# Path choice deferred past the main group loop, and a shorter divide chain in the per-group and per-bank combine steps

A Trainium2 kernel in raw Bass, reviewed for correctness before it was run.

## The reference

~~~python
import numpy as np
import jax
import jax.numpy as jnp
def _softmax(x, axis=-1):
    return jax.nn.softmax(x, axis=axis)
def _gelu(x):
    return jax.nn.gelu(x, approximate=True)
def _silu(x):
    return jax.nn.silu(x)
def _sigmoid(x):
    return jax.nn.sigmoid(x)
def _layernorm(x, axis=-1, eps=1e-05):
    m = jnp.mean(x, axis=axis, keepdims=True)
    v = jnp.var(x, axis=axis, keepdims=True)
    return (x - m) / jnp.sqrt(v + eps)
def _scatter_add(tgt, idx, src, axis=0):
    return tgt.at[idx].add(src)
def _segment_sum(src, seg, n):
    return jax.ops.segment_sum(src, seg, n)
kernel_name = 'mk_adj_preln_d1_adj_r2_0b76ef'
def setup_inputs(seed: int=0):
    np.random.seed(seed)
    _w = jnp.asarray
    def _rec_inputs():
        import jax
        import jax.numpy as jnp
        _gk = jax.random.key(seed)
        x = -0.0005207 + 1.001 * jax.random.normal(jax.random.fold_in(_gk, 1), (4096, 128), jnp.float32)
        _w = (1.0 + jnp.arange(4096, dtype=jnp.float32)) ** (-0.5)
        _w = _w / _w.mean()
        _pij = jnp.clip(0.00195312 * _w[:, None] * _w[None, :], 0.0, 1.0)
        _a = jax.random.uniform(jax.random.fold_in(_gk, 2), (4096, 4096)) < _pij
        adj = _a.astype(jnp.int32)
        return (x, adj)
    x, adj = _rec_inputs()
    def _L0_gnn_setup():
        import jax, jax.numpy as jnp
        import numpy as np
        N, IN_DIM, OUT_DIM = (4096, 128, 128)
        NEG_INF = -1000000000.0
        key = jax.random.key(seed)
        k1, k2, k3, k4 = jax.random.split(key, 4)
        X = jax.random.normal(k1, (N, IN_DIM), dtype=jnp.float32)
        A = jax.random.randint(k2, (N, N), 0, 2).astype(jnp.int32)
        W_fc = jax.random.normal(k3, (IN_DIM, OUT_DIM), dtype=jnp.float32) * (1.0 / np.sqrt(IN_DIM))
        b_fc = jnp.zeros((OUT_DIM,), dtype=jnp.float32)
        w_att = jax.random.normal(k4, (2 * OUT_DIM,), dtype=jnp.float32) * (1.0 / np.sqrt(2 * OUT_DIM))
        b_att = jnp.zeros((), dtype=jnp.float32)
        return {'X': X, 'A': A, 'W_fc': W_fc, 'b_fc': b_fc, 'w_att': w_att, 'b_att': b_att}
    _L0_gnn_all = _L0_gnn_setup()
    _L0_gnn_in = {k: v for k, v in _L0_gnn_all.items() if k in ('W_fc', 'b_fc', 'w_att', 'b_att')}
    del _L0_gnn_all
    return {'x': x, 'adj': adj, 'L0_gnn_W_fc': _L0_gnn_in['W_fc'], 'L0_gnn_b_fc': _L0_gnn_in['b_fc'], 'L0_gnn_w_att': _L0_gnn_in['w_att'], 'L0_gnn_b_att': _L0_gnn_in['b_att']}
def reference(x, adj, L0_gnn_W_fc, L0_gnn_b_fc, L0_gnn_w_att, L0_gnn_b_att):
    import jax
    import jax.numpy as jnp
    def _L0_gnn_ref(X, A, W_fc, b_fc, w_att, b_att):
        import jax, jax.numpy as jnp
        import numpy as np
        N, IN_DIM, OUT_DIM = (4096, 128, 128)
        NEG_INF = -1000000000.0
        H = X @ W_fc + b_fc
        d = H.shape[1]
        s_src = H @ w_att[:d]
        s_dst = H @ w_att[d:]
        scores = s_src[:, None] + s_dst[None, :] + b_att
        scores = jnp.where(A > 0, scores, jnp.float32(NEG_INF))
        alpha = jax.nn.softmax(scores, axis=1)
        return alpha @ H
    h = jnp.maximum(_layernorm(x, axis=-1), 0.0)
    x = x + _L0_gnn_ref(h, adj, L0_gnn_W_fc, L0_gnn_b_fc, L0_gnn_w_att, L0_gnn_b_att)
    return x
_drawn_inputs = setup_inputs
def setup_inputs(seed=0):
    import zlib
    import numpy as np
    out = dict(_drawn_inputs(seed))
    spreads = {'L0_gnn_b_fc': (0.0, 0.1)}
    factors = {}
    for name, (base, spread) in spreads.items():
        noise = np.random.default_rng([zlib.crc32(name.encode()), seed]).standard_normal(out[name].shape)
        drawn = base * np.exp(spread * noise) if base else spread * noise
        out[name] = jnp.asarray(drawn.astype(out[name].dtype))
    for name, factor in factors.items():
        out[name] = (out[name] * factor).astype(out[name].dtype)
    return out
~~~

## The kernel before

This version passed the check below.

~~~python
from contextlib import ExitStack
import concourse.bass as bass
from concourse import mybir
P = 128
ALU = mybir.AluOpType
ACT = mybir.ActivationFunctionType
BF16 = mybir.dt.bfloat16
F32 = mybir.dt.float32
I32 = mybir.dt.int32
AX_X = mybir.AxisListType.X
RMAX = bass.bass_isa.ReduceOp.max
RADD = bass.bass_isa.ReduceOp.add
SUB = 4
NEG_INF = -1.0e9
EPS = 1.0e-5
MAX_SPREAD = 40.0
LOWEST_SCORE = -9.0e8
def gnn_kernel(nc, x, adj_t, adj, w_fc, w_fc_t, b_fc, w_att, a_att, b_att, out):
    N, D = x.shape
    T = N // P
    GROUPS, CHUNKS = adj_t.shape[0], adj_t.shape[1]
    Q = T // CHUNKS
    XP = T // Q
    QUICK = 2
    UNITS = [(0, 1), (1, 2), (2, 4)] + [(t, t + Q) for t in range(Q, T, Q)]
    E = D + 2
    GP = D + 1
    GC = 3 * GP
    assert D == P and GROUPS * SUB == T and XP == CHUNKS
    with ExitStack() as ctx:
        def sb(name, shape, dt):
            return ctx.enter_context(nc.sbuf_tensor(name, shape, dt))
        def sem(name):
            return ctx.enter_context(nc.semaphore(name))
        adj_int = sb("adj_int", [P, CHUNKS, SUB, Q * P], I32)
        mask = sb("mask", [P, CHUNKS, SUB, Q * P], BF16)
        G_rows = sb("G", [P, T, GC + 1], BF16)
        G = G_rows[:, :, 0:GC].rearrange("p t (k e) -> p t k e", k=3)
        xs = sb("xs", [P, T, D], F32)
        HS = sb("HS", [P, T, E], F32)
        xc = sb("xc", [P, 2, Q, D], F32)
        hT = sb("hT", [P, 2, Q, P], F32)
        rest = sb("rest", [P, 2, Q, D], F32)
        evac_rows = sb("evac", [P, SUB, GC], F32)
        evac = evac_rows[:].rearrange("p s (k e) -> p s k e", k=3)
        num = sb("num", [P, SUB, D], F32)
        w_ext = sb("w_ext", [P, E], F32)
        w_t = sb("w_t", [P, D], F32)
        a_sb = sb("a_sb", [P, 2], F32)
        b_row = sb("b_row", [P, D], F32)
        ident = sb("ident", [P, P], F32)
        neg1 = sb("neg1", [1, P], F32)
        meanH = sb("meanH", [P, D], F32)
        part = sb("part", [P, Q, D], F32)
        prod = sb("prod", [P, Q, D], F32)
        stats = sb("stats", [P, T, 6], F32)
        mean = sb("mean", [P, T], F32)
        dm = sb("dm", [P, T], F32)
        var = sb("var", [P, T], F32)
        rstd = sb("rstd", [P, T], F32)
        nhalf = sb("nhalf", [P, T], F32)
        rsq = sb("rsq", [P, T], F32)
        seed = sb("seed", [P, T], I32)
        d0 = sb("d0", [P, T], F32)
        wt = sb("wt", [P, T], F32)
        wrest = sb("wrest", [P, T], F32)
        wr = sb("wr", [P, T], F32)
        dmx = sb("dmx", [P, 1], F32)
        dtop = sb("dtop", [1, 1], F32)
        negD = sb("negD", [P, 1], F32)
        den = sb("den", [P, SUB], F32)
        emp = sb("emp", [P, SUB], F32)
        rden = sb("rden", [P, SUB], F32)
        sneg = sb("sneg", [P, 2], F32)
        snegr = sb("snegr", [P, 2], F32)
        a_row = sb("a_row", [P, 2, D], F32)
        ab = sb("ab", [P, 2, D], F32)
        ba = sb("ba", [P, 2], F32)
        batt = sb("batt", [P, 1], F32)
        s_full = sb("s_full", [P, T], F32)
        low = sb("low", [P, 2], F32)
        flag = sb("flag", [P, 1], I32)
        wide = adj_int[:].rearrange("p c s n -> p (c s n)").rearrange("p (b j) -> p b j", b=4)
        gen_adj = wide[:, 0, :]
        gen_d = wide[:, 1, :].bitcast(F32)
        gen_s = wide[:, 2, :].bitcast(F32)
        gen_p = wide[:, 3, :].bitcast(F32)
        gen_H = mask[:].rearrange("p c s n -> p (c s n)").bitcast(F32)[:, 0:T * D].rearrange("p (t d) -> p t d", t=T)
        d_full = sb("d_full", [P, T], F32)
        gen_x = sb("gen_x", [P, D], F32)
        gen_nmax = sb("gen_nmax", [P, 1], F32)
        gen_den = sb("gen_den", [P, 1], F32)
        gen_rden = sb("gen_rden", [P, 1], F32)
        d_line = nc.dram_tensor("d_line", [P, T], F32)
        bank = ctx.enter_context(nc.psum_tensor("bank", [P, 8, 512], F32))
        ps_T = [bank[:, i, :] for i in range(2)]
        ps_H = [bank[:, 2 + 2 * i:4 + 2 * i, 0:2 * E] for i in range(2)]
        ps_gen = bank[:, 2, 0:D]
        ps_wa = bank[:, 6, 0:2]
        ps_dmx = bank[0:1, 6, 128:256]
        ps_negD = bank[:, 7, 0:1]
        s_w = sem("s_w")
        s_b = sem("s_b")
        s_x = [sem(f"s_x{k}") for k in range(XP)]
        s_adj = [sem(f"s_adj{c}") for c in range(CHUNKS)]
        s_last = [sem(f"s_last{s}") for s in range(SUB)]
        s_id0 = sem("s_id0")
        s_id = sem("s_id")
        s_wa = sem("s_wa")
        s_wext = sem("s_wext")
        s_dve = sem("s_dve")
        s_stats = sem("s_stats")
        s_xc = sem("s_xc")
        s_xc_last = sem("s_xc_last")
        s_T = sem("s_T")
        s_hT = sem("s_hT")
        s_H = sem("s_H")
        s_HS = sem("s_HS")
        s_dmx = sem("s_dmx")
        s_dmxT = sem("s_dmxT")
        s_dtop = sem("s_dtop")
        s_psD = sem("s_psD")
        s_negD = sem("s_negD")
        s_wt = sem("s_wt")
        s_wr = sem("s_wr")
        s_wparts = sem("s_wparts")
        s_g1 = sem("s_g1")
        s_rest = sem("s_rest")
        s_g2 = sem("s_g2")
        s_g3 = sem("s_g3")
        s_quick = sem("s_quick")
        s_mask = sem("s_mask")
        s_chunk = sem("s_chunk")
        s_evac = sem("s_evac")
        s_comb = sem("s_comb")
        s_res = sem("s_res")
        s_mean = sem("s_mean")
        s_meanH = sem("s_meanH")
        s_pool = sem("s_pool")
        s_xb = sem("s_xb")
        s_out = sem("s_out")
        s_ab = sem("s_ab")
        s_sneg = sem("s_sneg")
        s_snegr = sem("s_snegr")
        s_flag = sem("s_flag")
        g_d = sem("g_d")
        g_dline = sem("g_dline")
        g_dB = sem("g_dB")
        g_row = sem("g_row")
        g_read = sem("g_read")
        g_dve = sem("g_dve")
        g_score = sem("g_score")
        g_prob = sem("g_prob")
        g_T = sem("g_T")
        g_pT = sem("g_pT")
        g_mm = sem("g_mm")
        g_res = sem("g_res")
        g_out = sem("g_out")
        x_v = x.rearrange("(p t) d -> p t d", p=P)
        out_v = out.rearrange("(p t) d -> p t d", p=P)
        adj_v = adj.rearrange("(p t) j -> p t j", p=P)
        block = ctx.enter_context(nc.Block())
        @block.sync
        def _(sp):
            for k in range(XP):
                sp.dma_start(xs[:, k * Q:(k + 1) * Q, :], x_v[:, k * Q:(k + 1) * Q, :]).then_inc(s_x[k], 16)
                if k == 0:
                    sp.dma_start(w_t[:], w_fc_t).then_inc(s_w, 16)
                    sp.dma_start(a_sb[:], a_att).then_inc(s_w, 16)
                    sp.dma_start(w_ext[:, 0:D], w_fc).then_inc(s_w, 16)
            sp.dma_start(b_row[:], b_fc.partition_broadcast(P)).then_inc(s_b, 16)
            sp.dma_start(a_row[:].rearrange("p c d -> p (c d)"), w_att.partition_broadcast(P)).then_inc(s_ab, 16)
            sp.dma_start(batt[:], b_att.partition_broadcast(P)).then_inc(s_ab, 16)
            for c in range(CHUNKS):
                sp.dma_start(adj_int[:, c], adj_t[0, c]).then_inc(s_adj[c], 16)
            with sp.Fori(1, GROUPS - 1) as g:
                for c in range(CHUNKS):
                    sp.wait_ge(s_mask, (g - 1) * CHUNKS + c + 1)
                    sp.dma_start(adj_int[:, c], adj_t[bass.ds(g, 1), c].rearrange("o p s n -> (o p) s n")).then_inc(s_adj[c], 16)
            for c in range(CHUNKS):
                sp.wait_ge(s_mask, (GROUPS - 2) * CHUNKS + c + 1)
                if c < CHUNKS - 1:
                    sp.dma_start(adj_int[:, c], adj_t[GROUPS - 1, c]).then_inc(s_adj[c], 16)
            for s in range(SUB):
                sp.dma_start(adj_int[:, CHUNKS - 1, s], adj_t[GROUPS - 1, CHUNKS - 1][:, s]).then_inc(s_last[s], 16)
            sp.wait_ge(s_flag, 1)
            general = sp.value_load(flag[0:1, 0:1], min_val=0, max_val=1)
            with sp.If(general != 0):
                sp.wait_ge(g_d, 1)
                sp.dma_start(d_line.ap(), d_full[:]).then_inc(g_dline, 16)
                sp.wait_ge(g_dline, 16)
                sp.dma_start(gen_d, d_line.ap().rearrange("p t -> (p t)").partition_broadcast(P)).then_inc(g_dB, 16)
                sp.wait_ge(s_out, 16 * (GROUPS - 1 + SUB))
                with sp.Fori(0, T) as s:
                    sp.wait_ge(g_read, s + 1)
                    sp.dma_start(gen_adj, adj_v[:, bass.ds(s, 1), :].rearrange("p o j -> p (o j)")).then_inc(g_row, 16)
                    sp.dma_start(gen_x[:], x_v[:, bass.ds(s, 1), :].rearrange("p o d -> p (o d)")).then_inc(g_row, 16)
                    sp.wait_ge(g_res, s + 1)
                    sp.dma_start(out_v[:, bass.ds(s, 1), :].rearrange("p o d -> p (o d)"), gen_x[:]).then_inc(g_out, 16)
                    sp.wait_ge(g_out, s * 16 + 16)
                    sp.sem_inc(g_read, 1)
            sp.end_ifs()
        @block.gpsimd
        def _(pool):
            nc.gpsimd.memset(neg1[:], -1.0)
            nc.gpsimd.memset(ident[:], 0.0).then_inc(s_id0, 1)
            pool.wait_ge(s_id0, 1)
            nc.gpsimd.affine_select(out=ident[:], in_=ident[:], compare_op=ALU.not_equal, fill=1.0, base=0,
                                    pattern=[[-1, P]], channel_multiplier=1).then_inc(s_id, 1)
            for k in range(XP - 1):
                pool.wait_ge(s_mean, k + 1)
                if k >= 2:
                    pool.wait_ge(s_T, k - 1)
                nc.gpsimd.tensor_tensor(xc[:, k % 2], xs[:, k * Q:(k + 1) * Q, :],
                                        mean[:, k * Q:(k + 1) * Q].unsqueeze(2).to_broadcast([P, Q, D]),
                                        ALU.subtract).then_inc(s_xc, 1)
            pool.wait_ge(s_wt, 1)
            nc.gpsimd.tensor_copy(G[:, :, 0, D], wt[:]).then_inc(s_pool, 1)
            pool.wait_ge(s_pool, 1)
            nc.gpsimd.tensor_tensor(wrest[:], wt[:], G[:, :, 0, D], ALU.subtract).then_inc(s_pool, 1)
            pool.wait_ge(s_pool, 2)
            nc.gpsimd.tensor_copy(G[:, :, 1, D], wrest[:]).then_inc(s_pool, 1)
            pool.wait_ge(s_pool, 3)
            nc.gpsimd.tensor_tensor(G[:, :, 2, D], wrest[:], G[:, :, 1, D],
                                    ALU.subtract).then_inc(s_wparts, 1)
            for u, (t0, t1) in list(enumerate(UNITS))[QUICK:]:
                pool.wait_ge(s_g2, u - QUICK + 1)
                nc.gpsimd.tensor_tensor(G[:, t0:t1, 2, 0:D], rest[:, u % 2, 0:t1 - t0],
                                        G[:, t0:t1, 1, 0:D], ALU.subtract).then_inc(s_g3, 1)
            pool.wait_ge(s_sneg, 1)
            nc.gpsimd.partition_all_reduce(snegr[:], sneg[:], P, RMAX).then_inc(s_snegr, 1)
            step = 3
            pool.wait_ge(s_g3, len(UNITS) - QUICK)
            for k in range(XP):
                dst = part if k == 0 else prod
                nc.gpsimd.tensor_tensor(dst[:], HS[:, k * Q:(k + 1) * Q, 0:D],
                                        rstd[:, k * Q:(k + 1) * Q].unsqueeze(2).to_broadcast([P, Q, D]),
                                        ALU.mult).then_inc(s_pool, 1)
                step += 1
                pool.wait_ge(s_pool, step)
                if k > 0:
                    nc.gpsimd.tensor_tensor(part[:], part[:], prod[:], ALU.add).then_inc(s_pool, 1)
                    step += 1
                    pool.wait_ge(s_pool, step)
            half = Q // 2
            while half >= 1:
                nc.gpsimd.tensor_tensor(part[:, 0:half], part[:, 0:half], part[:, half:2 * half],
                                        ALU.add).then_inc(s_pool, 1)
                step += 1
                pool.wait_ge(s_pool, step)
                half //= 2
            nc.gpsimd.tensor_scalar(part[:, 0], part[:, 0], 1.0 / N, None, ALU.mult).then_inc(s_pool, 1)
            pool.wait_ge(s_pool, step + 1)
            nc.gpsimd.partition_all_reduce(meanH[:], part[:, 0, :], P, RADD).then_inc(s_meanH, 1)
            pool.wait_ge(s_b, 16)
            pool.wait_ge(s_xc, XP - 1)
            pool.wait_ge(s_xc_last, 1)
            for g in range(GROUPS):
                rows = xs[:, g * SUB:(g + 1) * SUB, :]
                nc.gpsimd.tensor_tensor(rows, rows, b_row[:].unsqueeze(1).to_broadcast([P, SUB, D]),
                                        ALU.add).then_inc(s_xb, 1)
        @block.scalar
        def _(act):
            for k in range(XP + 1):
                if k < XP:
                    act.wait_ge(s_T, k + 1)
                    if k >= 2:
                        act.wait_ge(s_H, k - 1)
                    nc.scalar.activation(hT[:, k % 2].rearrange("p q n -> p (q n)"), ps_T[k % 2], ACT.Relu).then_inc(s_hT, 1)
                if k >= 1:
                    act.wait_ge(s_H, k)
                    nc.scalar.copy(HS[:, (k - 1) * Q:k * Q, :].rearrange("p (b u) e -> p b (u e)", b=2),
                                   ps_H[(k - 1) % 2]).then_inc(s_HS, 1)
            act.wait_ge(s_negD, 1)
            nc.scalar.activation(wt[:], d0[:], ACT.Exp, bias=negD[:]).then_inc(s_wt, 1)
            act.wait_ge(s_wr, 1)
            for u in range(len(UNITS) + 1):
                if u < len(UNITS):
                    for t in range(*UNITS[u]):
                        last = nc.scalar.activation(G[:, t, 0, 0:D], HS[:, t, 0:D], ACT.Copy, scale=wr[:, t:t + 1])
                    last.then_inc(s_g1, 1)
                if u > QUICK:
                    t0, t1 = UNITS[u - 1]
                    act.wait_ge(s_rest, u)
                    nc.scalar.copy(G[:, t0:t1, 1, 0:D], rest[:, (u - 1) % 2, 0:t1 - t0]).then_inc(s_g2, 1)
            def empty_banks(g, half, products_done):
                act.wait_ge(s_chunk, products_done)
                act.wait_ge(s_comb, g + 1)
                for s in range(SUB):
                    nc.scalar.copy(evac_rows[:, s, :], bank[:, half * SUB + s, 0:GC]).then_inc(s_evac, 1)
                act.wait_ge(s_res, g + 1)
                rows = bass.ds(g * SUB, SUB)
                act.dma_start(out_v[:, rows, :], xs[:, rows, :]).then_inc(s_out, 16)
            with act.Fori(0, GROUPS // 2 - 1) as pair:
                for half in range(2):
                    empty_banks(pair * 2 + half, half, (pair * 2 + half + 1) * CHUNKS)
            empty_banks(GROUPS - 2, 0, (GROUPS - 1) * CHUNKS)
            for s in range(SUB):
                act.wait_ge(s_res, GROUPS - 1 + s + 1)
                row = (GROUPS - 1) * SUB + s
                act.dma_start(out_v[:, row, :], xs[:, row, :]).then_inc(s_out, 16)
            act.wait_ge(s_out, 16 * (GROUPS - 1 + SUB))
            act.wait_ge(s_flag, 1)
            general = act.value_load(flag[0:1, 0:1], min_val=0, max_val=1)
            with act.If(general != 0):
                with act.Fori(0, T) as s:
                    act.wait_ge(g_score, s + 1)
                    nc.scalar.activation(gen_p, gen_s, ACT.Exp, bias=gen_nmax[:],
                                         accum_out=gen_den[:]).then_inc(g_prob, 1)
                    for k in range(XP):
                        act.wait_ge(g_T, s * XP + k + 1)
                        if k >= 2:
                            act.wait_ge(g_mm, s * XP + k - 1)
                        nc.scalar.copy(hT[:, k % 2].rearrange("p q n -> p (q n)"), ps_T[k % 2]).then_inc(g_pT, 1)
            act.end_ifs()
        @block.vector
        def _(dve):
            chain = [0]
            def link(ins):
                chain[0] += 1
                ins.then_inc(s_dve, 1)
                dve.wait_ge(s_dve, chain[0])
            def means(k):
                dve.wait_ge(s_x[k], 16)
                for t in range(k * Q, (k + 1) * Q):
                    last = nc.vector.bn_stats(stats[:, t, :], xs[:, t, :])
                last.then_inc(s_stats, 1)
            def masks(g, c):
                dve.wait_ge(s_adj[c], (g + 1) * 16)
                return nc.vector.tensor_scalar(mask[:, c].rearrange("p s n -> p (s n)"),
                                               adj_int[:, c].rearrange("p s n -> p (s n)"), 0.0, None, ALU.is_gt)
            def rest_of(u):
                dve.wait_ge(s_g1, u + 1)
                if u >= QUICK + 2:
                    dve.wait_ge(s_g3, u - QUICK - 1)
                elif u >= 2:
                    dve.wait_ge(s_quick, u - 1)
                t0, t1 = UNITS[u]
                for t in range(t0, t1):
                    last = nc.vector.scalar_tensor_tensor(out=rest[:, u % 2, t - t0, :], in0=HS[:, t, 0:D],
                                                          scalar=wr[:, t:t + 1], in1=G[:, t, 0, 0:D],
                                                          op0=ALU.mult, op1=ALU.subtract)
                last.then_inc(s_rest, 1)
                if u < QUICK:
                    dve.wait_ge(s_rest, u + 1)
                    link(nc.vector.tensor_copy(G[:, t0:t1, 1, 0:D], rest[:, u % 2, 0:t1 - t0]))
                    nc.vector.tensor_tensor(G[:, t0:t1, 2, 0:D], rest[:, u % 2, 0:t1 - t0],
                                            G[:, t0:t1, 1, 0:D], ALU.subtract).then_inc(s_quick, 1)
            nc.vector.memset(den[:], 0.0).then_inc(s_comb, 1)
            nc.vector.memset(emp[:], 0.0).then_inc(s_evac, 1)
            dve.wait_ge(s_wa, 1)
            nc.vector.tensor_copy(w_ext[:, D:E], ps_wa).then_inc(s_wext, 1)
            means(0)
            for k in range(XP):
                if k + 1 < XP:
                    means(k + 1)
                tiles = slice(k * Q, (k + 1) * Q)
                dve.wait_ge(s_stats, k + 1)
                link(nc.vector.tensor_tensor(dm[:, tiles], stats[:, tiles, 4], stats[:, tiles, 1], ALU.subtract))
                nc.vector.scalar_tensor_tensor(out=mean[:, tiles], in0=dm[:, tiles], scalar=0.5,
                                               in1=stats[:, tiles, 1], op0=ALU.mult, op1=ALU.add).then_inc(s_mean, 1)
            link(nc.vector.tensor_tensor(var[:], stats[:, :, 2], stats[:, :, 5], ALU.add))
            link(nc.vector.scalar_tensor_tensor(out=dm[:], in0=dm[:], scalar=0.25, in1=dm[:],
                                                op0=ALU.mult, op1=ALU.mult))
            link(nc.vector.tensor_scalar(var[:], var[:], 1.0 / D, EPS, ALU.mult, ALU.add))
            link(nc.vector.tensor_tensor(var[:], var[:], dm[:], ALU.add))
            link(nc.vector.tensor_scalar(seed[:], var[:].bitcast(I32), 1, None, ALU.logical_shift_right))
            link(nc.vector.tensor_scalar(rstd[:].bitcast(I32), seed[:], -1.0, float(0x5F3759DF),
                                         ALU.mult, ALU.add))
            link(nc.vector.tensor_scalar(nhalf[:], var[:], -0.5, None, ALU.mult))
            for _ in range(3):
                link(nc.vector.tensor_tensor(rsq[:], rstd[:], rstd[:], ALU.mult))
                link(nc.vector.tensor_tensor(rsq[:], rsq[:], nhalf[:], ALU.mult))
                link(nc.vector.scalar_tensor_tensor(out=rstd[:], in0=rsq[:], scalar=1.5, in1=rstd[:],
                                                    op0=ALU.add, op1=ALU.mult))
            dve.wait_ge(s_mean, XP)
            dve.wait_ge(s_T, XP - 2)
            for q in range(Q):
                t = (XP - 1) * Q + q
                last = nc.vector.tensor_scalar(xc[:, (XP - 1) % 2, q, :], xs[:, t, :], mean[:, t:t + 1], None,
                                               ALU.subtract)
            last.then_inc(s_xc_last, 1)
            masks(0, 0).then_inc(s_mask, 1)
            masks(0, 1).then_inc(s_mask, 1)
            dve.wait_ge(s_HS, XP)
            link(nc.vector.tensor_tensor(d0[:], HS[:, :, D + 1], rstd[:], ALU.mult))
            nc.vector.reduce_max(dmx[:], d0[:], AX_X).then_inc(s_dmx, 1)
            dve.wait_ge(s_dmxT, 1)
            nc.vector.reduce_max(dtop[:], ps_dmx, AX_X).then_inc(s_dtop, 1)
            dve.wait_ge(s_psD, 1)
            nc.vector.tensor_copy(negD[:], ps_negD).then_inc(s_negD, 1)
            dve.wait_ge(s_wt, 1)
            nc.vector.tensor_tensor(wr[:], wt[:], rstd[:], ALU.mult).then_inc(s_wr, 1)
            dve.wait_ge(s_wr, 1)
            for u in range(len(UNITS)):
                rest_of(u)
                c = u - len(UNITS) + CHUNKS
                if c >= 2:
                    masks(0, c).then_inc(s_mask, 1)
            dve.wait_ge(s_ab, 32)
            dve.wait_ge(s_b, 16)
            for i in range(2):
                last = nc.vector.tensor_tensor(ab[:, i, :], a_row[:, i, :], b_row[:], ALU.mult)
            link(last)
            link(nc.vector.tensor_reduce(ba[:], ab[:], AX_X, ALU.add))
            link(nc.vector.tensor_tensor(s_full[:], HS[:, :, D], rstd[:], ALU.mult))
            link(nc.vector.tensor_scalar(s_full[:], s_full[:], ba[:, 0:1], None, ALU.add))
            nc.vector.tensor_reduce(sneg[:, 0:1], d0[:], AX_X, ALU.min, negate=True)
            nc.vector.tensor_reduce(sneg[:, 1:2], s_full[:], AX_X, ALU.min, negate=True).then_inc(s_sneg, 1)
            dve.wait_ge(s_snegr, 1)
            link(nc.vector.tensor_scalar(low[:, 0:1], snegr[:, 0:1], negD[:], MAX_SPREAD,
                                         ALU.subtract, ALU.is_le))
            link(nc.vector.tensor_tensor(low[:, 1:2], ba[:, 1:2], batt[:], ALU.add))
            link(nc.vector.tensor_scalar(low[:, 1:2], low[:, 1:2], snegr[:, 0:1], snegr[:, 1:2],
                                         ALU.subtract, ALU.subtract))
            link(nc.vector.scalar_tensor_tensor(out=low[:, 0:1], in0=low[:, 1:2], scalar=LOWEST_SCORE,
                                                in1=low[:, 0:1], op0=ALU.is_ge, op1=ALU.mult))
            nc.vector.tensor_scalar(flag[:], low[:, 0:1], 0.0, None, ALU.is_equal).then_inc(s_flag, 1)
            before_loop = chain[0]
            per_group = 5 + SUB
            AT = 2
            def chained(base):
                def step(i, ins):
                    ins.then_inc(s_dve, 1)
                    dve.wait_ge(s_dve, base + i)
                return step
            def add_parts(g, base):
                step = chained(base)
                dve.wait_ge(s_evac, (g + 1) * SUB + 1)
                step(1, nc.vector.tensor_tensor(num[:], evac[:, :, 0, 0:D], evac[:, :, 1, 0:D], ALU.add))
                step(2, nc.vector.tensor_tensor(num[:], num[:], evac[:, :, 2, 0:D], ALU.add))
                nc.vector.tensor_reduce(den[:], evac[:, :, :, D], AX_X, ALU.add).then_inc(s_comb, 1)
                dve.wait_ge(s_comb, g + 2)
            def combine(g, base):
                step = chained(base)
                step(3, nc.vector.tensor_scalar(emp[:], den[:], 0.0, None, ALU.is_equal))
                step(4, nc.vector.tensor_tensor(den[:], emp[:], den[:], ALU.add))
                step(5, nc.vector.reciprocal(rden[:], den[:]))
                dve.wait_ge(s_xb, g + 1)
                dve.wait_ge(s_meanH, 1)
                for s in range(SUB):
                    row = xs[:, bass.ds(g * SUB + s, 1), :].rearrange("p o d -> p (o d)")
                    ins = nc.vector.scalar_tensor_tensor(out=row, in0=num[:, s, :], scalar=rden[:, s:s + 1],
                                                         in1=row, op0=ALU.mult, op1=ALU.add)
                    ins.then_inc(s_dve, 1)
                dve.wait_ge(s_dve, base + 5 + SUB)
                for s in range(SUB):
                    row = xs[:, bass.ds(g * SUB + s, 1), :].rearrange("p o d -> p (o d)")
                    ins = nc.vector.scalar_tensor_tensor(out=row, in0=meanH[:], scalar=emp[:, s:s + 1],
                                                         in1=row, op0=ALU.mult, op1=ALU.add)
                ins.then_inc(s_res, 1)
            def combine_bank(s, base):
                step = chained(base)
                dve.wait_ge(s_chunk, GROUPS * CHUNKS - 1 + s + 1)
                row = xs[:, (GROUPS - 1) * SUB + s, :]
                col = slice(s, s + 1)
                step(1, nc.vector.tensor_scalar(emp[:, col], bank[:, SUB + s, D:D + 1], 0.0, None, ALU.is_equal))
                step(2, nc.vector.tensor_tensor(den[:, col], bank[:, SUB + s, D:D + 1], emp[:, col], ALU.add))
                nc.vector.reciprocal(rden[:, col], den[:, col]).then_inc(s_dve, 1)
                nc.vector.scalar_tensor_tensor(out=row, in0=meanH[:], scalar=emp[:, col], in1=row,
                                               op0=ALU.mult, op1=ALU.add).then_inc(s_dve, 1)
                dve.wait_ge(s_dve, base + 4)
                nc.vector.scalar_tensor_tensor(out=row, in0=bank[:, SUB + s, 0:D], scalar=rden[:, col], in1=row,
                                               op0=ALU.mult, op1=ALU.add).then_inc(s_res, 1)
            with dve.Fori(1, GROUPS - 1) as g:
                for c in range(CHUNKS):
                    dve.wait_ge(s_chunk, (g - 1) * CHUNKS + c + 1)
                    masks(g, c).then_inc(s_mask, 1)
                    if c == AT:
                        add_parts(g - 1, before_loop + (g - 1) * per_group)
                    if c == AT + 1:
                        combine(g - 1, before_loop + (g - 1) * per_group)
            for c in range(CHUNKS - 1):
                dve.wait_ge(s_chunk, (GROUPS - 2) * CHUNKS + c + 1)
                masks(GROUPS - 1, c).then_inc(s_mask, 1)
                if c == AT:
                    add_parts(GROUPS - 2, before_loop + (GROUPS - 2) * per_group)
                if c == AT + 1:
                    combine(GROUPS - 2, before_loop + (GROUPS - 2) * per_group)
            for s in range(SUB):
                dve.wait_ge(s_last[s], 16)
                nc.vector.tensor_scalar(mask[:, CHUNKS - 1, s], adj_int[:, CHUNKS - 1, s], 0.0, None,
                                        ALU.is_gt).then_inc(s_mask, 1)
            dve.wait_ge(s_xb, GROUPS)
            for s in range(SUB):
                combine_bank(s, before_loop + (GROUPS - 1) * per_group + s * 4)
            dve.wait_ge(s_flag, 1)
            general = dve.value_load(flag[0:1, 0:1], min_val=0, max_val=1)
            with dve.If(general != 0):
                dve.wait_ge(s_res, GROUPS - 1 + SUB)
                nc.vector.tensor_scalar(d_full[:], d0[:], ba[:, 1:2], None, ALU.add).then_inc(g_d, 1)
                for t in range(T):
                    last = nc.vector.scalar_tensor_tensor(out=gen_H[:, t, :], in0=HS[:, t, 0:D],
                                                          scalar=rstd[:, t:t + 1], in1=b_row[:],
                                                          op0=ALU.mult, op1=ALU.add)
                last.then_inc(g_read, 1)
                dve.wait_ge(g_read, 1)
                dve.wait_ge(g_dB, 16)
                with dve.Fori(0, T) as s:
                    dve.wait_ge(g_row, s * 32 + 32)
                    nc.vector.tensor_scalar(gen_s, gen_d, s_full[:, bass.ds(s, 1)], batt[:],
                                            ALU.add, ALU.add).then_inc(g_dve, 1)
                    dve.wait_ge(g_dve, s * 5 + 1)
                    nc.vector.scalar_tensor_tensor(out=gen_p, in0=gen_adj, scalar=0.0, in1=gen_s,
                                                   op0=ALU.is_gt, op1=ALU.mult).then_inc(g_dve, 1)
                    dve.wait_ge(g_dve, s * 5 + 2)
                    nc.vector.tensor_scalar(gen_s, gen_adj, 0.0, 1.0, ALU.is_gt, ALU.subtract).then_inc(g_dve, 1)
                    dve.wait_ge(g_dve, s * 5 + 3)
                    nc.vector.scalar_tensor_tensor(out=gen_s, in0=gen_s, scalar=-NEG_INF, in1=gen_p,
                                                   op0=ALU.mult, op1=ALU.add).then_inc(g_dve, 1)
                    dve.wait_ge(g_dve, s * 5 + 4)
                    nc.vector.tensor_reduce(gen_nmax[:], gen_s, AX_X, ALU.max, negate=True).then_inc(g_score, 1)
                    dve.wait_ge(g_prob, s + 1)
                    nc.vector.reciprocal(gen_rden[:], gen_den[:]).then_inc(g_dve, 1)
                    dve.wait_ge(g_dve, s * 5 + 5)
                    dve.wait_ge(g_mm, s * XP + XP)
                    nc.vector.scalar_tensor_tensor(out=gen_x[:], in0=ps_gen, scalar=gen_rden[:], in1=gen_x[:],
                                                   op0=ALU.mult, op1=ALU.add).then_inc(g_res, 1)
            dve.end_ifs()
        @block.tensor
        def _(pe):
            pe.wait_ge(s_w, 48)
            nc.tensor.matmul(ps_wa, w_t[:], a_sb[:], start=True, stop=True).then_inc(s_wa, 1)
            pe.wait_ge(s_id, 1)
            pe.wait_ge(s_wext, 1)
            for k in range(XP + 1):
                if k < XP:
                    if k < XP - 1:
                        pe.wait_ge(s_xc, k + 1)
                    else:
                        pe.wait_ge(s_xc_last, 1)
                    if k >= 2:
                        pe.wait_ge(s_hT, k - 1)
                    for q in range(Q):
                        last = nc.tensor.transpose(ps_T[k % 2][:, q * P:(q + 1) * P], xc[:, k % 2, q, :], ident[:])
                    last.then_inc(s_T, 1)
                if k >= 1:
                    j = k - 1
                    pe.wait_ge(s_hT, j + 1)
                    if j >= 2:
                        pe.wait_ge(s_HS, j - 1)
                    for q in range(Q):
                        last = nc.tensor.matmul(ps_H[j % 2][:, q // 2, (q % 2) * E:(q % 2 + 1) * E],
                                                hT[:, j % 2, q, :], w_ext[:], start=True, stop=True)
                    last.then_inc(s_H, 1)
            pe.wait_ge(s_dmx, 1)
            nc.tensor.transpose(ps_dmx, dmx[:], ident[:]).then_inc(s_dmxT, 1)
            pe.wait_ge(s_dtop, 1)
            nc.tensor.matmul(ps_negD, neg1[:], dtop[:], start=True, stop=True).then_inc(s_psD, 1)
            pe.wait_ge(s_wparts, 1)
            def products(g, half, c, added=False):
                pe.wait_ge(s_mask, g * CHUNKS + c + 1)
                for q in range(Q):
                    t = c * Q + q
                    starts = [t0 for t0, _ in UNITS]
                    if t in starts:
                        u = starts.index(t)
                        pe.wait_ge(s_quick, u + 1) if u < QUICK else pe.wait_ge(s_g3, u - QUICK + 1)
                    for s in range(SUB):
                        adj01 = mask[:, c, s, q * P:(q + 1) * P]
                        if not added:
                            last = nc.tensor.matmul(bank[:, half * SUB + s, 0:GC], adj01, G_rows[:, t, 0:GC],
                                                    start=(t == 0), stop=(t == T - 1))
                            continue
                        for k in range(3):
                            last = nc.tensor.matmul(bank[:, half * SUB + s, 0:GP], adj01, G[:, t, k, :],
                                                    start=(t == 0 and k == 0), stop=(t == T - 1 and k == 2))
                last.then_inc(s_chunk, 1)
            with pe.Fori(0, GROUPS // 2 - 1) as pair:
                for c in range(CHUNKS):
                    products(pair * 2, 0, c)
                pe.wait_ge(s_evac, pair * (2 * SUB) + 1)
                for c in range(CHUNKS):
                    products(pair * 2 + 1, 1, c)
                pe.wait_ge(s_evac, pair * (2 * SUB) + SUB + 1)
            for c in range(CHUNKS):
                products(GROUPS - 2, 0, c)
            pe.wait_ge(s_evac, (GROUPS - 2) * SUB + 1)
            for c in range(CHUNKS - 1):
                products(GROUPS - 1, 1, c, added=True)
            for s in range(SUB):
                pe.wait_ge(s_mask, GROUPS * CHUNKS - 1 + s + 1)
                for q in range(Q):
                    t = (CHUNKS - 1) * Q + q
                    for k in range(3):
                        last = nc.tensor.matmul(bank[:, SUB + s, 0:GP], mask[:, CHUNKS - 1, s, q * P:(q + 1) * P],
                                                G[:, t, k, :], start=False, stop=(t == T - 1 and k == 2))
                last.then_inc(s_chunk, 1)
            pe.wait_ge(s_flag, 1)
            general = pe.value_load(flag[0:1, 0:1], min_val=0, max_val=1)
            with pe.If(general != 0):
                with pe.Fori(0, T) as s:
                    pe.wait_ge(g_prob, s + 1)
                    pe.wait_ge(g_read, s + 1)
                    prob = gen_p.rearrange("m (p t) -> m t p", t=T)
                    for k in range(XP + 1):
                        if k < XP:
                            pe.wait_ge(g_pT, s * XP + k - 1) if k >= 2 else None
                            for q in range(Q):
                                last = nc.tensor.transpose(ps_T[k % 2][:, q * P:(q + 1) * P],
                                                           prob[:, k * Q + q, :], ident[:])
                            last.then_inc(g_T, 1)
                        if k >= 1:
                            j = k - 1
                            pe.wait_ge(g_pT, s * XP + j + 1)
                            for q in range(Q):
                                last = nc.tensor.matmul(ps_gen, hT[:, j % 2, q, :], gen_H[:, j * Q + q, :],
                                                        start=(j == 0 and q == 0), stop=(j == XP - 1 and q == Q - 1))
                            last.then_inc(g_mm, 1)
            pe.end_ifs()
def kernel(x, adj, L0_gnn_W_fc, L0_gnn_b_fc, L0_gnn_w_att, L0_gnn_b_att):
    import numpy as np
    import concourse.bacc as bacc
    from concourse.bass_utils import run_bass_kernel_spmd
    x, adj = np.asarray(x), np.asarray(adj)
    w, b = np.asarray(L0_gnn_W_fc), np.asarray(L0_gnn_b_fc)
    a, b_att = np.asarray(L0_gnn_w_att), np.asarray(L0_gnn_b_att)
    n, d = x.shape
    tiles = n // P
    chunks = 8
    adj_t = np.ascontiguousarray(
        adj.reshape(P, tiles // SUB, SUB, P, chunks, tiles // chunks).transpose(1, 4, 3, 2, 5, 0)
    ).reshape(tiles // SUB, chunks, P, SUB, tiles // chunks * P)
    arrays = {
        "x": x, "adj_t": adj_t, "adj": adj, "w_fc": w, "w_fc_t": np.ascontiguousarray(w.T), "b_fc": b,
        "w_att": a, "a_att": np.ascontiguousarray(a.reshape(2, d).T), "b_att": b_att.reshape(1),
    }
    nc = bacc.Bacc("TRN2", target_bir_lowering=False, num_devices=1)
    ins = [nc.dram_tensor(k, v.shape, mybir.dt.from_np(v.dtype), kind="ExternalInput").ap() for k, v in arrays.items()]
    out = nc.dram_tensor("out", x.shape, mybir.dt.from_np(x.dtype), kind="ExternalOutput").ap()
    gnn_kernel(nc, *ins, out)
    return run_bass_kernel_spmd(nc, [arrays], core_ids=[0]).results[0]["out"]
~~~

## The change

The choice between the fast path and the general path is only needed at the end, so its cross-partition reduce moves to the tail of the Pool stream and its Vector arithmetic moves after the main loop, into `choose_path` with its own semaphore `s_path`. Vector can then start its group loop without waiting for that reduce. The divide is shortened too: the denominator is clamped with `max(den, TINY)` instead of having `emp` added to it. The empty-row test and the clamp are therefore independent and can be issued back to back.

~~~diff
--- before.py
+++ after.py
@@ -12,8 +12,9 @@
 RADD = bass.bass_isa.ReduceOp.add
 SUB = 4
 NEG_INF = -1.0e9
 EPS = 1.0e-5
+TINY = 1.0e-30
 MAX_SPREAD = 40.0
 LOWEST_SCORE = -9.0e8
 def gnn_kernel(nc, x, adj_t, adj, w_fc, w_fc_t, b_fc, w_att, a_att, b_att, out):
     N, D = x.shape
@@ -141,8 +142,9 @@
         s_out = sem("s_out")
         s_ab = sem("s_ab")
         s_sneg = sem("s_sneg")
         s_snegr = sem("s_snegr")
+        s_path = sem("s_path")
         s_flag = sem("s_flag")
         g_d = sem("g_d")
         g_dline = sem("g_dline")
         g_dB = sem("g_dB")
@@ -226,10 +228,8 @@
             for u, (t0, t1) in list(enumerate(UNITS))[QUICK:]:
                 pool.wait_ge(s_g2, u - QUICK + 1)
                 nc.gpsimd.tensor_tensor(G[:, t0:t1, 2, 0:D], rest[:, u % 2, 0:t1 - t0],
                                         G[:, t0:t1, 1, 0:D], ALU.subtract).then_inc(s_g3, 1)
-            pool.wait_ge(s_sneg, 1)
-            nc.gpsimd.partition_all_reduce(snegr[:], sneg[:], P, RMAX).then_inc(s_snegr, 1)
             step = 3
             pool.wait_ge(s_g3, len(UNITS) - QUICK)
             for k in range(XP):
                 dst = part if k == 0 else prod
@@ -258,8 +258,10 @@
             for g in range(GROUPS):
                 rows = xs[:, g * SUB:(g + 1) * SUB, :]
                 nc.gpsimd.tensor_tensor(rows, rows, b_row[:].unsqueeze(1).to_broadcast([P, SUB, D]),
                                         ALU.add).then_inc(s_xb, 1)
+            pool.wait_ge(s_sneg, 1)
+            nc.gpsimd.partition_all_reduce(snegr[:], sneg[:], P, RMAX).then_inc(s_snegr, 1)
         @block.scalar
         def _(act):
             for k in range(XP + 1):
                 if k < XP:
@@ -406,17 +408,8 @@
             link(nc.vector.tensor_tensor(s_full[:], HS[:, :, D], rstd[:], ALU.mult))
             link(nc.vector.tensor_scalar(s_full[:], s_full[:], ba[:, 0:1], None, ALU.add))
             nc.vector.tensor_reduce(sneg[:, 0:1], d0[:], AX_X, ALU.min, negate=True)
             nc.vector.tensor_reduce(sneg[:, 1:2], s_full[:], AX_X, ALU.min, negate=True).then_inc(s_sneg, 1)
-            dve.wait_ge(s_snegr, 1)
-            link(nc.vector.tensor_scalar(low[:, 0:1], snegr[:, 0:1], negD[:], MAX_SPREAD,
-                                         ALU.subtract, ALU.is_le))
-            link(nc.vector.tensor_tensor(low[:, 1:2], ba[:, 1:2], batt[:], ALU.add))
-            link(nc.vector.tensor_scalar(low[:, 1:2], low[:, 1:2], snegr[:, 0:1], snegr[:, 1:2],
-                                         ALU.subtract, ALU.subtract))
-            link(nc.vector.scalar_tensor_tensor(out=low[:, 0:1], in0=low[:, 1:2], scalar=LOWEST_SCORE,
-                                                in1=low[:, 0:1], op0=ALU.is_ge, op1=ALU.mult))
-            nc.vector.tensor_scalar(flag[:], low[:, 0:1], 0.0, None, ALU.is_equal).then_inc(s_flag, 1)
             before_loop = chain[0]
             per_group = 5 + SUB
             AT = 2
             def chained(base):
@@ -432,11 +425,11 @@
                 nc.vector.tensor_reduce(den[:], evac[:, :, :, D], AX_X, ALU.add).then_inc(s_comb, 1)
                 dve.wait_ge(s_comb, g + 2)
             def combine(g, base):
                 step = chained(base)
-                step(3, nc.vector.tensor_scalar(emp[:], den[:], 0.0, None, ALU.is_equal))
-                step(4, nc.vector.tensor_tensor(den[:], emp[:], den[:], ALU.add))
-                step(5, nc.vector.reciprocal(rden[:], den[:]))
+                nc.vector.tensor_scalar(emp[:], den[:], 0.0, None, ALU.is_equal).then_inc(s_dve, 1)
+                step(4, nc.vector.tensor_scalar(rden[:], den[:], TINY, None, ALU.max))
+                step(5, nc.vector.reciprocal(rden[:], rden[:]))
                 dve.wait_ge(s_xb, g + 1)
                 dve.wait_ge(s_meanH, 1)
                 for s in range(SUB):
                     row = xs[:, bass.ds(g * SUB + s, 1), :].rearrange("p o d -> p (o d)")
@@ -449,28 +442,44 @@
                     ins = nc.vector.scalar_tensor_tensor(out=row, in0=meanH[:], scalar=emp[:, s:s + 1],
                                                          in1=row, op0=ALU.mult, op1=ALU.add)
                 ins.then_inc(s_res, 1)
             def combine_bank(s, base):
-                step = chained(base)
                 dve.wait_ge(s_chunk, GROUPS * CHUNKS - 1 + s + 1)
                 row = xs[:, (GROUPS - 1) * SUB + s, :]
                 col = slice(s, s + 1)
-                step(1, nc.vector.tensor_scalar(emp[:, col], bank[:, SUB + s, D:D + 1], 0.0, None, ALU.is_equal))
-                step(2, nc.vector.tensor_tensor(den[:, col], bank[:, SUB + s, D:D + 1], emp[:, col], ALU.add))
+                weight = bank[:, SUB + s, D:D + 1]
+                nc.vector.tensor_scalar(den[:, col], weight, TINY, None, ALU.max).then_inc(s_dve, 1)
+                nc.vector.tensor_scalar(emp[:, col], weight, 0.0, None, ALU.is_equal).then_inc(s_dve, 1)
+                dve.wait_ge(s_dve, base + 1)
                 nc.vector.reciprocal(rden[:, col], den[:, col]).then_inc(s_dve, 1)
+                dve.wait_ge(s_dve, base + 2)
                 nc.vector.scalar_tensor_tensor(out=row, in0=meanH[:], scalar=emp[:, col], in1=row,
                                                op0=ALU.mult, op1=ALU.add).then_inc(s_dve, 1)
                 dve.wait_ge(s_dve, base + 4)
                 nc.vector.scalar_tensor_tensor(out=row, in0=bank[:, SUB + s, 0:D], scalar=rden[:, col], in1=row,
                                                op0=ALU.mult, op1=ALU.add).then_inc(s_res, 1)
+            def choose_path():
+                dve.wait_ge(s_snegr, 1)
+                nc.vector.tensor_scalar(low[:, 0:1], snegr[:, 0:1], negD[:], MAX_SPREAD,
+                                        ALU.subtract, ALU.is_le).then_inc(s_path, 1)
+                nc.vector.tensor_tensor(low[:, 1:2], ba[:, 1:2], batt[:], ALU.add).then_inc(s_path, 1)
+                dve.wait_ge(s_path, 2)
+                nc.vector.tensor_scalar(low[:, 1:2], low[:, 1:2], snegr[:, 0:1], snegr[:, 1:2],
+                                        ALU.subtract, ALU.subtract).then_inc(s_path, 1)
+                dve.wait_ge(s_path, 3)
+                nc.vector.scalar_tensor_tensor(out=low[:, 0:1], in0=low[:, 1:2], scalar=LOWEST_SCORE,
+                                               in1=low[:, 0:1], op0=ALU.is_ge, op1=ALU.mult).then_inc(s_path, 1)
+                dve.wait_ge(s_path, 4)
+                nc.vector.tensor_scalar(flag[:], low[:, 0:1], 0.0, None, ALU.is_equal).then_inc(s_flag, 1)
             with dve.Fori(1, GROUPS - 1) as g:
                 for c in range(CHUNKS):
                     dve.wait_ge(s_chunk, (g - 1) * CHUNKS + c + 1)
                     masks(g, c).then_inc(s_mask, 1)
                     if c == AT:
                         add_parts(g - 1, before_loop + (g - 1) * per_group)
                     if c == AT + 1:
                         combine(g - 1, before_loop + (g - 1) * per_group)
+            choose_path()
             for c in range(CHUNKS - 1):
                 dve.wait_ge(s_chunk, (GROUPS - 2) * CHUNKS + c + 1)
                 masks(GROUPS - 1, c).then_inc(s_mask, 1)
                 if c == AT:
~~~

## The check

The check is the build for the chip, then a run in the instruction-level simulator with its race detector on. The run must end, and the outputs must be finite and agree with the reference within bounds. The ways it can end:

A. it passes
B. a data race: two accesses to the same memory (SBUF, PSUM or DRAM) that nothing orders, a PSUM bank conflict among them
C. a semaphore race: a wait that different increments can meet, or an increment or clear that is not ordered with a wait and can change what the wait sees
D. deadlock or hang: instructions wait on each other for ever, whether the build finds the cycle, the simulator stops, or the run times out
E. NaN or inf turns up in an output or on the way
F. wrong values: finite, but they differ from the reference by more than the check allows
G. a read of memory that was never written or still holds another tile's data, or an access out of bounds
H. the build refuses the kernel: no space, an operand or instruction that the hardware rules do not allow, or a check of the builder such as low-precision accumulation
I. the chip stops the program with an error

## The review, before the run

Sizes: T = 32, GROUPS = 8, SUB = 4, CHUNKS = XP = 8, Q = 4, 10 units, `per_group` = 9.

**Deadlock from the moved reduce.** Vector now waits for `s_snegr` only after its Fori loop. Pool reaches that reduce after `meanH` and eight `s_xb` additions. Their remaining waits (`s_pool`, `s_g3`, `s_b`, `s_xc`, `s_xc_last`, `s_sneg`) are all met by work that does not depend on Vector's loop. Inside the loop Vector needs `s_xb` and `s_meanH`, both earlier in Pool than `s_snegr`. SP, ACT and PE wait for `s_flag` only at their ends, after everything `choose_path` depends on. No cycle.

**Order that Pool lost.** The old `s_sneg` wait stood before the `meanH` work, which reads `HS` and `rstd`. Pool still passes `pool.wait_ge(s_wt, 1)`. ACT raises `s_wt` after waiting for `s_negD`, and Vector raises `s_negD` after `dve.wait_ge(s_HS, XP)` and the linked `rstd` chain. Both reads stay ordered.

The in-place `xs` additions still wait for `s_xc` and `s_xc_last`. The last `bn_stats` reads and the last `s_mean` precede `s_xc_last` on Vector. Safe.

**Order that Vector lost.** Without the early `s_snegr` wait, Vector enters the loop sooner. It writes `mask` behind `s_chunk` and `s_adj`, `num` and `den` behind `s_evac`, and `xs` rows behind `s_xb`. None of these relied on `s_snegr`.

**`s_dve` counts.** `before_loop` is read from `chain[0]` and shrinks with the removed links, while `choose_path` never touches `s_dve`. Each group adds 2 in `add_parts`, 3 in `combine` (`emp`, clamp, reciprocal) and 4 row updates, which is 9. Groups 0 to 5 run in the Fori and group 6 in the tail: 7 × 9 matches `(GROUPS - 1) * per_group`. `combine_bank` adds 4 per bank (clamp, `emp`, reciprocal, mean update), matching `s * 4`.

**`combine`.** `emp` and the clamp both read `den`, which is complete after `dve.wait_ge(s_comb, g + 2)`. The wait for `base + 4` needs both increments, so `rden` is ready for its in-place reciprocal and `emp` is done too. The row updates follow `base + 5`, and the `emp` updates follow `base + 5 + SUB`. Earlier readers of `rden` ended before the previous group's `base + 9` wait. The reuse of `emp` is ordered as before.

**`combine_bank`, the place that deserves the least trust.** The wait for `base + 1` stands with two increments outstanding. Both come from Vector in order, so the first to land is the clamp's and `den` is ready for the reciprocal. The wait for `base + 2` covers `emp`. The wait for `base + 4` covers the reciprocal and the row update before the final operation. The passing version already waits for a partial count: `means(k + 1)` is issued before `dve.wait_ge(s_stats, k + 1)`.

The PSUM reads follow `s_chunk` at 64 + s, after bank s's last matmul. PE then works in other banks.

**`choose_path`.** `s_path` gets 4 increments. The wait for 2 covers both initial columns, 3 covers the in-place second column, and 4 covers the product before `flag` is written. `negD`, `ba` and `batt` were settled before the loop.

**Numerics.** An empty row has an exactly zero numerator, and its reciprocal is 1e30, so the product is 0 and finite. `emp` then adds `meanH`. On the fast path the spread is at most 40, so a non-empty denominator is at least about e^-40 = 4e-18, far above 1e-30, and the clamp leaves it alone. `emp` tests the raw value before any clamp can hide a zero: `den` is no longer modified in `combine`, and `combine_bank` tests `weight`.

**Build.** One extra semaphore fits. The new operations use forms already present, with 32-bit operands and a single PSUM input.

Chances: A 91%, B 3%, C 2%, D 1%, E 0.5%, F 1.5%, G 0.5%, H 0.4%, I 0.1%.
Forecast: A.

## The result

The version passed the check.

## Which parts matter

Each of these was run through the same check:

- the change without its part at lines 262 to 418 (from `@block.scalar`) of the kernel before: deadlocked ("DeadlockException: Deadlock detected! / simulate(): machine quiescent with 10 timeline(s) still parked — deadlock: /   core 0 I-1369: parked on SemWait { wait: SyncWait { sync_type: semaphore, id: 147, ant_name: Some("s_mask"), wait_mode: sem_ge_reg, wait_value: None, wait_reg: Some("PE_tmp_1366") }, receive_overhead_ns: 12 }")
- the change without its part at lines 453 to 460 (from `step = chained(base)`) of the kernel before: passed the check
- the change without its part at lines 465 to 473 (from `with dve.Fori(1, GROUPS - 1) as g:`) of the kernel before: deadlocked ("DeadlockException: Deadlock detected! / simulate(): machine quiescent with 5 timeline(s) still parked — deadlock: /   core 0 I-170: parked on SemWait { wait: SyncWait { sync_type: semaphore, id: 161, ant_name: Some("s_flag"), wait_mode: sem_ge_imm, wait_value: Some(1), wait_reg: None }, receive_overhead_ns: 0 }")

## Why

**The moved path choice.** In the changed version Pool's stream ends with `pool.wait_ge(s_sneg, 1)` and the reduce that raises `s_snegr`. Vector raises `s_sneg` before its group loop and waits for `s_snegr` in `choose_path()`, after the loop. Inside the loop the only semaphores of Pool's that Vector itself waits for are `s_xb` and `s_meanH`. Both precede the reduce in Pool's order, as does the `s_g3` that PE needs, and Pool's remaining waits are met by work that does not depend on Vector's loop. There is no cycle.

Two runs with a part left out show that the move is one unit.

- Without the part at lines 262 to 418, Pool's early reduce is gone and the late one is not added. Vector keeps `dve.wait_ge(s_snegr, 1)` before its loop, and nothing raises `s_snegr`. Vector has by then raised `s_mask` 8 times, for group 0. PE gets through group 0, and its first unmet wait by count is 9, at group 1, chunk 0. Vector would raise it inside the loop, after the wait where it is stuck. The tool names PE parked on `s_mask` with a register value, which agrees. This is a missing producer, so the run says nothing about a wrong order.
- Without the part at lines 465 to 473, `choose_path` is neither defined nor called. No line then raises `s_flag`, while SP, ACT, Vector and PE each wait for it near the end of their streams. The tool names a wait on `s_flag` for 1, with 5 timelines parked. The fifth is not identified.

**The `s_dve` counts.** Waits in the group loop are absolute: `before_loop + (g - 1) * per_group`. Each group adds 2 in `add_parts`, 3 before the row updates and 4 in them, so 9. In `combine` the `emp` test keeps its increment without a wait, so `step(4, ...)` covers the test and the clamp together. Had that `.then_inc(s_dve, 1)` been dropped, the count would stop at `base + 3` and Vector would hang on the first trip (not run). Had `choose_path` counted on `s_dve`, its extra increments would let group 6's later waits pass early (not run). Its own `s_path`, waited at 2, 3 and 4, avoids that.

**The last group's banks.** `combine_bank` waits for `base + 1` with two increments outstanding. The clamp is issued first, so its increment lands first and `den` is ready for the reciprocal. The wait for `base + 2` covers `emp`, and the wait for `base + 4` covers the reciprocal and the row update. Swapping the clamp and the test while keeping the waits would leave the reciprocal reading `den` unprotected (not run). The run with the old body of this function also passed. Both bodies make 4 increments, so this part is not needed for correctness.

**Reuse of `emp`.** The last reader raises `s_res`. ACT waits for it before it copies the next group's banks. Those copies raise `s_evac`, which Vector awaits before `combine` writes `emp` again. For the last group ACT makes no copies: `combine_bank` writes `emp` after its wait for `s_chunk`, which PE raises after `s_mask` increments that Vector issues behind group 6's last reader, so this order also rests on Vector finishing in issue order.

**Numerics.** The test for an empty row reads the raw denominator. An empty row gives 0 × 1e30 = 0, and `emp` then adds `meanH`. On the fast path the spread is at most 40, so a non-empty denominator is at least about 4e-18 and `TINY` leaves it alone.

**Not settled.** No run leaves out the new lines of `combine` alone or Pool's removal alone. No output shows which way `flag` fell, so it is open whether the general path was run. No timing is shown.

## On a chip

A simulator pass leaves open whether Vector's increments arrive on the chip in the order that the waits for `base + 1` and `base + 2` rely on, and whether the change saves any time; nothing shown measures either. The Trainium skill's VectorE page reports that a dependent Vector instruction with no semaphore between can read stale data on trn2, and the code puts a wait before each new dependent read.

## The review in hindsight

The forecast was right. The deciding steps were listing what Pool must pass before the moved reduce and finding that none of it depends on Vector's loop, and recounting `s_dve` as 2 + 3 + 4 = 9 per group and 4 per bank.

It marked `combine_bank` as the place that deserves the least trust and closed it with Vector's issue order and a precedent from the kernel before: `means(k + 1)` is issued before the wait on `s_stats`. The run without the rewrite of that function passed too, so both forms pass the check.

One step was thin. "The reuse of `emp` is ordered as before" names no line. In `combine` the order runs from `s_res` through ACT's wait to `s_evac` and back to Vector, and into `combine_bank` from `s_mask` through PE to `s_chunk`; both could have been quoted.

## What to carry to other kernels

When a producer and its consumer move to new places in different engine streams, list every wait that the producer's engine must pass first and check that none depends on the consumer's later work. Check also that exactly one producer remains: both deadlocks in the runs above came from a semaphore that nothing raised. When links leave a chain with absolute semaphore values, recount the increments per trip, and keep a semaphore wait before every dependent read on the same Vector engine, since the Trainium skill's VectorE page reports stale reads without one.
